# A change to a kernel

A Trainium2 kernel in raw Bass. Each change is traced through the code before it is run; then its result is given, and at the end why.

## The inputs

From the reference program:

~~~python
kernel_name = 'mk_xattn_ffn_d1_seqx_r8_4145a1'
~~~

The reference program's inputs, by name, type and shape:

~~~text
x: float32 [4, 256, 256]
ctx_512: float32 [4, 256, 64]
L0_xattn_Wq: float32 [64, 64]
L0_xattn_Wk: float32 [64, 64]
L0_xattn_gamma_raw: float32 []
L0_ffn_router_w: float32 [32, 256]
L0_ffn_router_b: float32 [32]
L0_ffn_gate_w: float32 [32, 192, 256]
L0_ffn_up_w: float32 [32, 192, 256]
L0_ffn_down_w: float32 [32, 256, 192]
L0_ffn_shared_gate_w: float32 [192, 256]
L0_ffn_shared_up_w: float32 [192, 256]
L0_ffn_shared_down_w: float32 [256, 192]
~~~

## The kernel

This version passes the check below. Parts that the changes do not touch are left out, as marked.

~~~python
import concourse.bass as bass
from concourse import mybir
from contextlib import ExitStack
P = 128
NB, N, H, DC = 4, 256, 256, 64
TOK = NB * N
NJ = TOK // P
E, I, TOPK = 32, 192, 4
KTH = int(N * 0.3)
EPS = 1e-5
ROUTE_SCALE = 1.8
SIM_SCALE = 1.0 / 16.0
KH = H // P
IC = I // 2
GU = 2 * I
XW = H + E
MAX_TILES = E + (TOK * TOPK - E) // P
UNROLL = 4
LEAD = 3
GROUPS = -(-MAX_TILES // UNROLL)
NCOL = 72
assert NCOL >= GROUPS * UNROLL + 2 + LEAD and NCOL % 4 == 0
ROWS = TOK + P
NEG = -3.0e38
WGRP = 4
def build(nc, x, ctx_t, wqk, gamma, router_w, router_b, w_gu, w_down, ws_gu, ws_down, out):
    f32, f16 = mybir.dt.float32, mybir.dt.float16
    i32, u32 = mybir.dt.int32, mybir.dt.uint32
    ALU = mybir.AluOpType
    ACT = mybir.ActivationFunctionType
    AX = mybir.AxisListType.X
    rows_dram = nc.dram_tensor("token_rows", (ROWS, XW), f32, kind="Internal").ap()
    acc_dram = [nc.dram_tensor(f"acc{a}", (ROWS, H), f32, kind="Internal").ap() for a in range(2)]
    ctx = ExitStack()
    with ctx:
        def sb(name, shape, dt=f32):
            return ctx.enter_context(nc.sbuf_tensor(name, shape, dt))
        def sem(name):
            return ctx.enter_context(nc.semaphore(name))
        wgu_sb = sb("wgu_sb", [P, E, KH * GU])
        wd_sb = sb("wd_sb", [IC, E, 2 * H])
        wsgu_sb = sb("wsgu_sb", [P, KH * GU])
        wsd_sb = sb("wsd_sb", [IC, 2 * H])
        rw_sb = sb("rw_sb", [P, KH * E])
        rb_sb = sb("rb_sb", [P, E])
        x_sb = sb("x_sb", [P, NJ, H])
        xg_sb = x_sb[:, 0:5, :].rearrange("p j h -> p (j h)")[:, 0:4 * XW].rearrange("p (u w) -> p u w", u=4)
        arena = sb("arena", [P, 4864])
        ctx_sb = arena[0:DC, 0:1024]
        qt_sb = arena[0:DC, 1024:2048]
        kt_sb = arena[0:DC, 2048:3072]
        s_sb = arena[:, 3072:3584].rearrange("p (i n) -> p i n", i=2)
        sig_sb = arena[:, 3584:4096].rearrange("p (i n) -> p i n", i=2)
        a_sb = arena[:, 4096:4608].rearrange("p (i n) -> p i n", i=2)
        onehot = arena[:, 0:512].bitcast(f16).rearrange("p (c e) -> p c e", e=E)
        prod = arena[:, 512:1536].rearrange("p (c e) -> p c e", e=E)
        slot_oh = arena[:, 1536:3584].bitcast(f16).rearrange("p (c s) -> p c s", s=P)
        tile_oh = arena[:, 3584:3584 + 16 * NCOL].bitcast(f16).rearrange("p (c t) -> p c t", t=NCOL)
        work_sb = sb("work_sb", [P, 2, N])
        wqk_sb = sb("wqk_sb", [DC, 2 * DC])
        xn_sb = sb("xn_sb", [P, 2, H])
        xt_sb = sb("xt_sb", [P, 2, KH * P])
        sg_sb = sb("sg_sb", [P, 2, I])
        h_sb = sb("h_sb", [P, 2, I])
        iota_i = h_sb[:, 0, 0:P].bitcast(i32)
        ht_sb = sb("ht_sb", [IC, 2, 2 * P])
        y_sb = sb("y_sb", [P, 2, H])
        gu_cp = sb("gu_cp", [P, GU])
        ident = sb("ident", [P, P])
        zero_sb = sb("zero_sb", [P, XW])
        ones_f = sb("ones_f", [P, E])
        ones_h = sb("ones_h", [P, P], f16)
        before_h = sb("before_h", [P, P], f16)
        iota_f = sb("iota_f", [P, P])
        iota_h = sb("iota_h", [P, P], f16)
        pidx_i = sb("pidx_i", [P, NJ], i32)
        tok1 = sb("tok1", [P, NJ])
        pad_row = sb("pad_row", [P, 1])
        pidx = sb("pidx", [P, 1])
# ... lines 80 to 86 left out
        r2 = sb("r2", [P, 5, 2])
        m8 = sb("m8", [P, 2, 8])
# ... lines 89 to 97 left out
        ntl = work_sb[:, 0, 0:4 * E].rearrange("p (n e) -> p n e", e=E)
        srank = work_sb[:, 1, :].rearrange("p (j e) -> p j e", e=E)
# ... lines 100 to 102 left out
        ecol = sb("ecol", [P, 1])
        ediag = sb("ediag", [P, NCOL], f16)
        etile = sb("etile", [P, NCOL])
        etile_i = sb("etile_i", [P, NCOL], i32)
        tmp_t = sb("tmp_t", [P, NCOL])
        slot_row = sb("slot_row", [P, NCOL], i32)
        ring_row = sb("ring_row", [P, 2, 7], i32)
        groups_i = sb("groups_i", [P, 2], i32)
        zero_i = sb("zero_i", [P, 1], i32)
        wjunk = sb("wjunk", [P, E])
        wslot = sb("wslot", [P, UNROLL])
        pk = [ctx.enter_context(nc.psum_tensor(f"pk{n}", [P, 512], f32)) for n in range(8)]
        l_ctx, l_x, l_gam, l_rt, l_ws = sem("l_ctx"), sem("l_x"), sem("l_gam"), sem("l_rt"), sem("l_ws")
        l_w = [sem(f"l_w{n}") for n in range(2 * E // WGRP)]
        c_pool, c_dve, c_ready = sem("c_pool"), sem("c_dve"), sem("c_ready")
        qk_mm, qk_ev = sem("qk_mm"), sem("qk_ev")
        sim_mm, sim_ev, masked = sem("sim_mm"), sem("sim_ev"), sem("masked")
        gam_rdy, st1_rdy, pre_rdy, pool_ch = sem("gam_rdy"), sem("st1_rdy"), sem("pre_rdy"), sem("pool_ch")
        chain_k = [sem(f"chain_k{i}") for i in range(2)]
        dve_ch = sem("dve_ch")
        at_mm, x1_rdy, st2_rdy, xn_rdy = sem("at_mm"), sem("x1_rdy"), sem("st2_rdy"), sem("xn_rdy")
        xnt_mm, xnt_ev, lg_mm, lg_ev = sem("xnt_mm"), sem("xnt_ev"), sem("lg_mm"), sem("lg_ev")
        sgu_mm, sgu_ev, sh_rdy, sht_mm, sht_ev = sem("sgu_mm"), sem("sgu_ev"), sem("sh_rdy"), sem("sht_mm"), sem("sht_ev")
        sy_mm, sy_ev, sacc = sem("sy_mm"), sem("sy_ev"), sem("sacc")
        d_rows = [sem(f"d_rows{i}") for i in range(2)]
        d_acc = [sem(f"d_acc{i}") for i in range(2)]
        d_zero, d_comb = sem("d_zero"), sem("d_comb")
        v_rdy, ex_rdy, comb_rdy, oh_rdy, rank_mm = sem("v_rdy"), sem("ex_rdy"), sem("comb_rdy"), sem("oh_rdy"), sem("rank_mm")
        ed_rdy, et_mm, slots_rdy, soh_rdy, toh_rdy, tab_mm = (sem(n) for n in ("ed_rdy", "et_mm", "slots_rdy", "soh_rdy", "toh_rdy", "tab_mm"))
        tab_rdy = sem("tab_rdy")
        g_done = [sem(f"g_done{u}") for u in range(UNROLL)]
# ... lines 134 to 136 left out
        sc_done = [sem(f"sc_done{a}") for a in range(2)]
# ... lines 138 to 144 left out
        def _(sp):
            sp.dma_start(ctx_sb, ctx_t).then_inc(l_ctx, 16)
            sp.dma_start(wqk_sb[:, :], wqk).then_inc(l_ctx, 16)
            sp.dma_start(x_sb[:, :, :], x.rearrange("(j p) h -> p j h", p=P)).then_inc(l_x, 16)
            sp.dma_start(wsgu_sb[:, :], ws_gu).then_inc(l_ws, 16)
            sp.dma_start(wsd_sb[:, :], ws_down).then_inc(l_ws, 16)
            for n in range(E // WGRP):
                e0 = n * WGRP
                sp.dma_start(wgu_sb[:, e0:e0 + WGRP, :], w_gu[:, e0:e0 + WGRP, :]).then_inc(l_w[2 * n], 16)
                sp.dma_start(wd_sb[:, e0:e0 + WGRP, :], w_down[:, e0:e0 + WGRP, :]).then_inc(l_w[2 * n + 1], 16)
            sp.wait_ge(c_ready, 1)
            sp.dma_start(rows_dram[TOK:ROWS, :], zero_sb[:, :]).then_inc(d_zero, 16)
            for j in range(NJ):
                sp.dma_start(acc_dram[1][j * P:(j + 1) * P, :], zero_sb[:, 0:H]).then_inc(d_zero, 16)
            for b in range(NB):
                for i in range(2):
                    r0 = (2 * b + i) * P
                    sp.wait_ge(xn_rdy, 2 * b + i + 1)
                    sp.dma_start(rows_dram[r0:r0 + P, 0:H], xn_sb[:, i, :]).then_inc(d_rows[i], 16)
                for i in range(2):
                    r0 = (2 * b + i) * P
                    sp.wait_ge(sacc, 2 * b + i + 1)
                    sp.dma_start(acc_dram[0][r0:r0 + P, :], y_sb[:, i, :]).then_inc(d_acc[i], 16)
            sp.wait_ge(scattered, 1)
            sp.wait_ge(experts_end, 1)
            for b in range(NB):
                for a in range(2):
                    sp.dma_start(fin[:, a, 2 * b:2 * b + 2, :],
                                 acc_dram[a][b * N:(b + 1) * N, :].rearrange("(j p) h -> p j h", p=P)).then_inc(f_ld[b], 16)
            for b in range(NB):
                sp.wait_ge(f_add, b + 1)
                sp.dma_start(out[b * N:(b + 1) * N, :].rearrange("(j p) h -> p j h", p=P),
                             fin[:, 0, 2 * b:2 * b + 2, :]).then_inc(f_st, 16)
            sp.wait_ge(f_st, 16 * NB)
        @block.gpsimd
        def _(pool):
            pool.memset(zero_sb[:, :], 0.0).then_inc(c_ready, 1)
            pool.memset(half[:, :], -0.5).then_inc(c_pool, 1)
            pool.memset(ident[:, :], 0.0).then_inc(c_pool, 1)
            pool.memset(ones_h[:, :], 1.0).then_inc(c_pool, 1)
            pool.memset(ones_f[:, :], 1.0).then_inc(c_pool, 1)
            pool.memset(zero_i[:, :], 0).then_inc(c_pool, 1)
            pool.iota(iota_i, [[1, P]], base=0, channel_multiplier=0).then_inc(c_pool, 1)
            pool.iota(pidx_i[:, :], [[P, NJ]], base=0, channel_multiplier=1).then_inc(c_pool, 1)
            pool.wait_ge(c_ready, 1)
            for a in range(2):
                pool.dma_start(acc_dram[a][TOK:ROWS, :], zero_sb[:, 0:H]).then_inc(sc_done[a], 16)
            pool.wait_ge(c_pool, 7)
            pool.affine_select(out=ident[:, :], in_=ident[:, :], compare_op=ALU.not_equal, fill=1.0, base=0,
                               pattern=[[-1, P]], channel_multiplier=1).then_inc(c_pool, 1)
            pool.affine_select(out=before_h[:, :], in_=ones_h[:, :], compare_op=ALU.is_gt, fill=0.0, base=0,
                               pattern=[[1, P]], channel_multiplier=-1).then_inc(c_pool, 1)
            pool.tensor_copy(iota_f[:, :], iota_i).then_inc(c_pool, 1)
            pool.tensor_copy(iota_h[:, :], iota_i).then_inc(c_pool, 1)
            pool.tensor_copy(pidx[:, :], pidx_i[:, 0:1]).then_inc(c_pool, 1)
            pool.tensor_scalar(tok1[:, :], pidx_i[:, :], 1.0, None, ALU.add).then_inc(c_pool, 1)
            pool.tensor_scalar(pad_row[:, :], pidx_i[:, 0:1], float(TOK + 1), None, ALU.add).then_inc(c_pool, 1)
            pool.wait_ge(gam_rdy, 1)
            pool.tensor_scalar(gam[:, 2:3], gam[:, 1:2], -1.0, 1.0, ALU.mult, ALU.add).then_inc(c_pool, 1)
            pool.tensor_scalar(gam[:, 3:4], gam[:, 1:2], 0.5, None, ALU.mult).then_inc(c_pool, 1)
            pool.wait_ge(c_pool, 16)
            chain = [0]
            def link(ins):
                chain[0] += 1
                ins.then_inc(pool_ch, 1)
                pool.wait_ge(pool_ch, chain[0])
            def rstd(t, mean, var, n):
                link(pool.tensor_scalar(t[:, 0, :], var, EPS, None, ALU.add))
                link(pool.tensor_tensor(out=t[:, 1, :], in0=t[:, 0, :], in1=half[:, 0:1].to_broadcast([P, n]), op=ALU.pow))
                link(pool.tensor_tensor(out=t[:, 2, :], in0=t[:, 1, :], in1=t[:, 1, :], op=ALU.mult))
                link(pool.tensor_tensor(out=t[:, 3, :], in0=t[:, 2, :], in1=t[:, 0, :], op=ALU.mult))
                link(pool.tensor_scalar(t[:, 2, :], t[:, 3, :], -0.5, 1.5, ALU.mult, ALU.add))
                link(pool.tensor_scalar(t[:, 4, :], mean, -1.0, None, ALU.mult))
                link(pool.tensor_tensor(out=t[:, 1, :], in0=t[:, 1, :], in1=t[:, 2, :], op=ALU.mult))
# ... lines 219 to 223 left out
            for j in range(NJ):
                pool.tensor_scalar(x_sb[:, j, :], x_sb[:, j, :], r1[:, 2, j:j + 1], r1[:, 3, j:j + 1],
                                   ALU.mult, ALU.add).then_inc(pre_rdy, 1)
            for b in range(NB):
                pool.wait_ge(st2_rdy, b + 1)
                rstd(r2, mv2[:, :, 0], mv2[:, :, 1], 2)
                for i in range(2):
                    if b:
                        pool.wait_ge(xnt_mm, 2 * b - 1 + i)
                        pool.wait_ge(d_rows[i], 16 * b)
                    pool.tensor_scalar(xn_sb[:, i, :], x_sb[:, 2 * b + i, :], r2[:, 4, i:i + 1], r2[:, 1, i:i + 1],
                                       ALU.add, ALU.mult).then_inc(xn_rdy, 1)
                for i in range(2):
                    n = 2 * b + i
                    pool.wait_ge(sgu_ev, n + 1)
                    if n >= 2:
                        pool.wait_ge(sht_mm, n - 1)
                    link(pool.tensor_tensor(out=h_sb[:, i, :], in0=gu_cp[:, 0:I], in1=sg_sb[:, 0, :], op=ALU.mult))
                    pool.tensor_tensor(out=h_sb[:, i, :], in0=h_sb[:, i, :], in1=gu_cp[:, I:GU], op=ALU.mult).then_inc(sh_rdy, 1)
                for i in range(2):
                    n = 2 * b + i
                    pool.wait_ge(sy_ev, n + 1)
                    pool.tensor_tensor(out=y_sb[:, i, :], in0=y_sb[:, i, :], in1=x_sb[:, n, :], op=ALU.add).then_inc(sacc, 1)
            pool.wait_ge(slots_rdy, 1)
            for c in range(NJ * TOPK):
                last = pool.tensor_scalar(tile_oh[:, c, :], iota_h[:, 0:NCOL], sl_p[:, 1, c:c + 1],
                                          tok1[:, c // TOPK:c // TOPK + 1], ALU.is_equal, ALU.mult)
            last.then_inc(toh_rdy, 1)
            def gather(rows, u):
                pool.indirect_dma_start(xg_sb[:, u, :], None, rows_dram,
                                        bass.IndirectOffsetOnAxis(ap=rows.bitcast(u32), axis=0)).then_inc(g_done[u], 16)
            pool.wait_ge(d_zero, 16 * (NJ + 1))
            pool.wait_ge(d_comb, 16)
            for i in range(2):
                pool.wait_ge(d_rows[i], 16 * NB)
                pool.wait_ge(d_acc[i], 16 * NB)
            pool.wait_ge(tab_rdy, 1)
            for t in range(LEAD + 2):
                if t >= UNROLL:
                    pool.wait_ge(t_mm, t - UNROLL + 1)
                    pool.wait_ge(w_rdy, t - UNROLL + 1)
                gather(slot_row[:, t:t + 1], t % UNROLL)
            groups = pool.value_load(groups_i[0:1, 1:2], min_val=1, max_val=GROUPS)
            with pool.Fori(0, GROUPS) as g:
                with pool.If(g < groups):
                    for k in range(UNROLL):
                        h, v = k // 2, (k + 5) % UNROLL
                        if k % 2 == 0:
                            pool.wait_ge(t_mm, g * UNROLL + k + 3)
                            pool.tensor_tensor(out=ring_row[:, h, :], in0=slot_row[:, bass.ds(g * UNROLL + k, 7)],
                                               in1=zero_i[:, :].to_broadcast([P, 7]), op=ALU.add).then_inc(row_cp, 1)
                        pool.wait_ge(t_mm, g * UNROLL + k + 2)
                        pool.wait_ge(w_rdy, g * UNROLL + k + 2)
# ... lines 277 to 279 left out
                        pool.wait_ge(y_ev, g * UNROLL + k + 2)
                        pool.wait_ge(sc_done[k % 2], g * (8 * UNROLL) + 16 + 16 * (k // 2))
                        pool.sem_inc(issued, 1)
                        pool.wait_ge(row_cp, 1)
                        pool.indirect_dma_start(acc_dram[k % 2],
                                                bass.IndirectOffsetOnAxis(ap=ring_row[:, h, k % 2:k % 2 + 1].bitcast(u32), axis=0),
                                                y_sb[:, k % 2, :], None, compute_op=ALU.add).then_inc(sc_done[k % 2], 16)
                        if k % 2:
                            pool.sem_clear(row_cp)
            for a in range(2):
                pool.wait_ge(sc_done[a], groups * (8 * UNROLL) + 16)
            pool.sem_inc(scattered, 1)
            for u in range(UNROLL):
                pool.wait_ge(g_done[u], groups * 16 + (32 if u == 0 else 16))
        @block.scalar
        def _(act):
# ... lines 296 to 298 left out
            act.wait_ge(l_gam, 16)
            act.activation(gam[:, 1:2], gam[:, 0:1], ACT.Sigmoid).then_inc(gam_rdy, 1)
            def qk_copy(hf):
                for m, dst in enumerate((qt_sb, kt_sb)):
                    act.wait_ge(qk_mm, 2 * hf + m + 1)
                    act.activation(dst[:, hf * 512:(hf + 1) * 512], pk[4 + 2 * hf + m][0:DC, :], ACT.Copy).then_inc(qk_ev, 1)
            def sims(b):
                for i in range(2):
                    act.wait_ge(sim_mm, 2 * b + i + 1)
                    if b:
                        act.wait_ge(masked, 2 * b - 1 + i)
                    act.activation(s_sb[:, i, :], pk[1 + i][:, 0:N], ACT.Copy).then_inc(sim_ev, 1)
                    act.activation(sig_sb[:, i, :], pk[1 + i][:, 0:N], ACT.Sigmoid, scale=SIM_SCALE).then_inc(sim_ev, 1)
            qk_copy(0)
            sims(0)
            qk_copy(1)
            for b in range(NB):
                if b + 1 < NB:
                    sims(b + 1)
                for i in range(2):
                    n = 2 * b + i
                    act.wait_ge(xnt_mm, n + 1)
                    if n >= 2:
                        act.wait_ge(sgu_mm, n - 1)
                    act.activation(xt_sb[:, i, :], pk[4][:, 0:KH * P], ACT.Copy).then_inc(xnt_ev, 1)
                for i in range(2):
                    n = 2 * b + i
                    act.wait_ge(sgu_mm, n + 1)
                    if n:
                        act.wait_ge(sh_rdy, n)
                    act.activation(sg_sb[:, 0, :], pk[6][:, 0:I], ACT.Sigmoid)
                    act.activation(gu_cp[:, :], pk[6][:, 0:GU], ACT.Copy).then_inc(sgu_ev, 1)
                for i in range(2):
                    n = 2 * b + i
                    act.wait_ge(sht_mm, n + 1)
                    act.activation(ht_sb[:, i, :], pk[7][0:IC, 0:2 * P], ACT.Copy).then_inc(sht_ev, 1)
                    act.wait_ge(sy_mm, n + 1)
                    if b:
                        act.wait_ge(d_acc[i], 16 * b)
                    act.activation(y_sb[:, i, :], pk[7][:, 2 * P:2 * P + H], ACT.Copy).then_inc(sy_ev, 1)
            act.wait_ge(v_rdy, 1)
            act.activation(ex[:, :, :], ex[:, :, :], ACT.Exp).then_inc(ex_rdy, 1)
            act.wait_ge(comb_rdy, 1)
            act.dma_start(rows_dram[0:TOK, H:XW].rearrange("(j p) e -> p j e", p=P), comb[:, :, :]).then_inc(d_comb, 16)
            act.preload_act_table(ACT.Silu)
            for t in range(2):
                act.wait_ge(g_mm, t + 1)
                act.activation(sg_sb[:, t, :], pk[2 + t][:, 0:I], ACT.Silu).then_inc(g_silu, 1)
            act.wait_ge(ht_mm, 1)
            act.activation(ht_sb[:, 0, :], pk[4][0:IC, 0:2 * P], ACT.Copy).then_inc(ht_ev, 1)
            act.sem_inc(y_ev, 1)
            groups = act.value_load(groups_i[0:1, 1:2], min_val=1, max_val=GROUPS)
            with act.Fori(0, GROUPS) as g:
                with act.If(g < groups):
                    for k in range(UNROLL):
                        act.wait_ge(g_mm, g * UNROLL + k + 3)
                        act.wait_ge(h_rdy, g * UNROLL + k + 1)
                        act.activation(sg_sb[:, k % 2, :], pk[2 + k % 2][:, 0:I], ACT.Silu).then_inc(g_silu, 1)
                        act.wait_ge(ht_mm, g * UNROLL + k + 2)
                        act.activation(ht_sb[:, (k + 1) % 2, :], pk[4 + (k + 1) % 2][0:IC, 0:2 * P], ACT.Copy).then_inc(ht_ev, 1)
                        act.wait_ge(y_mm, g * UNROLL + k + 1)
                        act.wait_ge(w_rdy, g * UNROLL + k + 1)
                        if k < 2:
                            act.wait_ge(sc_done[k % 2], g * (8 * UNROLL) + 16)
                        else:
                            act.wait_ge(sc_done[k % 2], g * (8 * UNROLL) + 32)
                        act.activation(y_sb[:, k % 2, :], pk[6 + k % 2][:, 0:H], ACT.Copy, scale=wslot[:, k:k + 1]).then_inc(y_ev, 1)
        @block.vector
        def _(dve):
# ... lines 368 to 377 left out
            def link(ins):
                chain[0] += 1
                ins.then_inc(dve_ch, 1)
                dve.wait_ge(dve_ch, chain[0])
            def step(i, make):
                if count[i]:
                    dve.wait_ge(chain_k[i], count[i])
                count[i] += 1
                make().then_inc(chain_k[i], 1)
            def x1(b):
                dve.wait_ge(at_mm, b + 1)
                dve.wait_ge(pre_rdy, 2 * b + 2)
                dve.wait_ge(c_pool, 16)
                for i in range(2):
                    j = 2 * b + i
                    last = dve.scalar_tensor_tensor(out=x_sb[:, j, :], in0=pk[3][:, i * N:(i + 1) * N], scalar=gam[:, 3:4],
                                                    in1=x_sb[:, j, :], op0=ALU.mult, op1=ALU.add)
                chain[0] += 1
                last.then_inc(dve_ch, 1)
                dve.wait_ge(dve_ch, chain[0])
                if b:
                    dve.wait_ge(xn_rdy, 2 * b)
                for i in range(2):
                    last = dve.bn_stats(st2[:, i, :], x_sb[:, 2 * b + i, :])
                link(last)
                for i in range(2):
                    last = dve.bn_aggr(mv2[:, i, :], st2[:, i, :])
                last.then_inc(st2_rdy, 1)
            def router(b):
                dve.wait_ge(lg_mm, 2 * b + 2)
                dve.wait_ge(l_rt, 32)
                chain[0] += 1
                dve.tensor_tensor(out=lg_sb[:, :, :], in0=pk[5][:, 0:2 * E].rearrange("p (i e) -> p i e", i=2),
                                  in1=rb_sb[:, :].rearrange("p (o e) -> p o e", o=1).to_broadcast([P, 2, E]),
                                  op=ALU.add).then_inc(dve_ch, 1)
                dve.wait_ge(dve_ch, chain[0])
                for i in range(2):
                    last = dve.max(v8[:, 2 * b + i, :], lg_sb[:, i, :])
                chain[0] += 1
                last.then_inc(dve_ch, 1)
                dve.wait_ge(dve_ch, chain[0])
                for i in range(2):
                    last = dve.max_index(i8[:, 2 * b + i, :], v8[:, 2 * b + i, :], lg_sb[:, i, :])
                last.then_inc(lg_ev, 1)
            full = (KTH - 1) // 8
            for b in range(NB):
                for r in range(full + 1):
                    for i in range(2):
                        if r == 0:
                            dve.wait_ge(sim_ev, 4 * b + 2 * i + 1)
                            src = s_sb[:, i, :]
                        else:
                            src = work_sb[:, i, :]
                        step(i, lambda: dve.max(m8[:, i, :], src))
                    if r < full:
                        for i in range(2):
                            src = s_sb[:, i, :] if r == 0 else work_sb[:, i, :]
                            step(i, lambda: dve.match_replace(out=work_sb[:, i, :], in_to_replace=m8[:, i, :],
                                                              in_values=src, imm_value=NEG))
                    if b and r == 3:
                        x1(b - 1)
                    if b and r == 8:
                        router(b - 1)
                kth = (KTH - 1) % 8
                for i in range(2):
                    dve.wait_ge(chain_k[i], count[i])
                    dve.wait_ge(sim_ev, 4 * b + 2 * i + 2)
                    if b:
                        dve.wait_ge(at_mm, b)
                    dve.scalar_tensor_tensor(out=a_sb[:, i, :], in0=s_sb[:, i, :], scalar=m8[:, i, kth:kth + 1],
                                             in1=sig_sb[:, i, :], op0=ALU.is_ge, op1=ALU.mult).then_inc(masked, 1)
            dve.wait_ge(masked, 2 * NB)
            x1(NB - 1)
            router(NB - 1)
            dve.wait_ge(lg_ev, NB)
            dve.tensor_tensor(out=ex[:, :, :], in0=v8[:, :, 0:TOPK], in1=v8[:, :, 0:1].to_broadcast([P, NJ, TOPK]),
                              op=ALU.subtract).then_inc(v_rdy, 1)
# ... lines 455 to 466 left out
            link(dve.tensor_tensor(out=prod, in0=onehot, in1=rw_b, op=ALU.mult))
            dve.tensor_reduce(comb[:, :, :], prod.rearrange("p (j k) e -> p j e k", k=TOPK), axis=AX, op=ALU.add).then_inc(comb_rdy, 1)
            dve.wait_ge(rank_mm, 1)
            link(dve.tensor_scalar(cnt_i[:, 0, :], pk[0][:, NJ * E:NJ * E + E], float(P - 1), None, ALU.add))
# ... lines 471 to 482 left out
                                   in0=onehot.rearrange("p (j k) e -> p j k e", k=TOPK), in1=srank_b, op=ALU.mult))
            link(dve.reduce_sum(sl_f[:, :], prod, axis=AX))
            link(dve.tensor_copy(sl_i[:, 0, :], sl_f[:, :]))
            dve.tensor_scalar(sl_i[:, 1, :], sl_i[:, 0, :], P - 1, None, ALU.bitwise_and)
            link(dve.tensor_scalar(sl_i[:, 2, :], sl_i[:, 0, :], 7, None, ALU.logical_shift_right))
            dve.tensor_copy(sl_p[:, :, :], sl_i[:, 1:3, :]).then_inc(slots_rdy, 1)
            link(dve.tensor_scalar(wjunk[:, :], ntl[:, 1, :], pidx[:, 0:1], 0.0, ALU.is_le, ALU.add, accum_out=ecol[:, :]))
            dve.tensor_scalar(ediag[:, :], ident[:, 0:NCOL], ecol[:, 0:1], None, ALU.mult).then_inc(ed_rdy, 1)
            dve.wait_ge(slots_rdy, 1)
            for c in range(NJ * TOPK):
                last = dve.tensor_scalar(slot_oh[:, c, :], iota_h[:, :], sl_p[:, 0, c:c + 1], None, ALU.is_equal)
            last.then_inc(soh_rdy, 1)
            dve.wait_ge(et_mm, 1)
# ... lines 496 to 499 left out
            dve.scalar_tensor_tensor(out=slot_row[:, :], in0=pk[1][:, 0:NCOL], scalar=-1.0, in1=tmp_t[:, :],
                                     op0=ALU.add, op1=ALU.add).then_inc(tab_rdy, 1)
            def weights_of(expert_col, u):
                dve.scalar_tensor_tensor(out=srank[:, u, :], in0=iota_f[:, 0:E], scalar=expert_col,
                                         in1=xg_sb[:, u, H:XW], op0=ALU.is_equal, op1=ALU.mult,
                                         accum_out=wslot[:, u:u + 1]).then_inc(w_rdy, 1)
            def rows_out(k):
                dve.tensor_copy(xt_sb[:, k % 2, :], pk[k % 2][:, 0:KH * P]).then_inc(t_ev, 1)
            def gated(k):
                dve.tensor_tensor(out=h_sb[:, k % 2, :], in0=pk[2 + k % 2][:, I:GU], in1=sg_sb[:, k % 2, :],
                                  op=ALU.mult).then_inc(h_rdy, 1)
            groups = dve.value_load(groups_i[0:1, 1:2], min_val=1, max_val=GROUPS)
            for t in range(3):
# ... lines 513 to 531 left out
            for b in range(NB):
                dve.wait_ge(f_ld[b], 32)
                dve.tensor_tensor(out=fin[:, 0, 2 * b:2 * b + 2, :], in0=fin[:, 0, 2 * b:2 * b + 2, :],
                                  in1=fin[:, 1, 2 * b:2 * b + 2, :], op=ALU.add).then_inc(f_add, 1)
        @block.tensor
        def _(pe):
            pe.wait_ge(l_ctx, 32)
            def qk(hf):
                for m in range(2):
                    pe.matmul(pk[4 + 2 * hf + m][0:DC, :], wqk_sb[:, m * DC:(m + 1) * DC], ctx_sb[:, hf * 512:(hf + 1) * 512],
                              start=True, stop=True).then_inc(qk_mm, 1)
            def sims(b):
                pe.wait_ge(qk_ev, 2 * (b // 2) + 2)
                for i in range(2):
                    if b:
                        pe.wait_ge(sim_ev, 4 * (b - 1) + 2 * i + 2)
                    r0 = (2 * b + i) * P
                    pe.matmul(pk[1 + i][:, 0:N], qt_sb[:, r0:r0 + P], kt_sb[:, b * N:(b + 1) * N],
                              start=True, stop=True).then_inc(sim_mm, 1)
            qk(0)
            sims(0)
            qk(1)
            pe.wait_ge(c_pool, 16)
            pe.wait_ge(qk_ev, 4)
            for b in range(NB):
                if b + 1 < NB:
                    sims(b + 1)
                pe.wait_ge(masked, 2 * b + 2)
                if b:
                    pe.wait_ge(st2_rdy, b)
# ... lines 562 to 568 left out
                for i in range(2):
                    n = 2 * b + i
                    pe.wait_ge(xn_rdy, n + 1)
                    if n:
                        pe.wait_ge(xnt_ev, n)
                    for c in range(KH):
                        last = pe.transpose(pk[4][:, c * P:(c + 1) * P], xn_sb[:, i, c * P:(c + 1) * P], ident[:, :])
                    last.then_inc(xnt_mm, 1)
                if b:
                    pe.wait_ge(lg_ev, b)
                pe.wait_ge(l_rt, 32)
                for i in range(2):
                    pe.wait_ge(xnt_ev, 2 * b + i + 1)
# ... lines 582 to 586 left out
                for i in range(2):
                    n = 2 * b + i
                    if n:
                        pe.wait_ge(sgu_ev, n)
                    for c in range(KH):
                        last = pe.matmul(pk[6][:, 0:GU], xt_sb[:, i, c * P:(c + 1) * P], wsgu_sb[:, c * GU:(c + 1) * GU],
                                         start=c == 0, stop=c == KH - 1)
                    last.then_inc(sgu_mm, 1)
                for i in range(2):
                    n = 2 * b + i
                    pe.wait_ge(sh_rdy, n + 1)
                    if n:
                        pe.wait_ge(sy_ev, n)
                    for c in range(2):
                        last = pe.transpose(pk[7][0:IC, c * P:(c + 1) * P], h_sb[:, i, c * IC:(c + 1) * IC], ident[:, :])
                    last.then_inc(sht_mm, 1)
                    pe.wait_ge(sht_ev, n + 1)
                    for c in range(2):
                        last = pe.matmul(pk[7][:, 2 * P:2 * P + H], ht_sb[:, i, c * P:(c + 1) * P], wsd_sb[:, c * H:(c + 1) * H],
                                         start=c == 0, stop=c == 1)
                    last.then_inc(sy_mm, 1)
            pe.wait_ge(oh_rdy, 1)
            oh = onehot.rearrange("p (j k) e -> p j k e", k=TOPK)
            for k in range(TOPK):
                pe.matmul(pk[0][:, 0:NJ * E], before_h[:, :], oh[:, :, k, :], start=k == 0, stop=False, skip_group_check=True)
            for j in range(NJ):
# ... lines 613 to 617 left out
            pe.wait_ge(ed_rdy, 1)
            pe.matmul(pk[2][:, 0:NCOL], ones_h[:, :], ediag[:, :], start=True, stop=True).then_inc(et_mm, 1)
            pe.wait_ge(soh_rdy, 1)
            pe.wait_ge(toh_rdy, 1)
# ... lines 622 to 624 left out
            for s in l_w:
                pe.wait_ge(s, 16)
            def rows_t(k, u):
                for c in range(KH):
                    last = pe.transpose(pk[k % 2][:, c * P:(c + 1) * P], xg_sb[:, u, c * P:(c + 1) * P], ident[:, :])
                last.then_inc(t_mm, 1)
            def gate_up(k, e):
                for c in range(KH):
                    last = pe.matmul(pk[2 + k % 2][:, 0:GU], xt_sb[:, k % 2, c * P:(c + 1) * P],
                                     wgu_sb[:, bass.ds(e, 1), c * GU:(c + 1) * GU], start=c == 0, stop=c == KH - 1)
                last.then_inc(g_mm, 1)
            def h_t(k):
                for c in range(2):
                    last = pe.transpose(pk[4 + k % 2][0:IC, c * P:(c + 1) * P], h_sb[:, k % 2, c * IC:(c + 1) * IC], ident[:, :])
                last.then_inc(ht_mm, 1)
            def down(k, e):
                for c in range(2):
                    last = pe.matmul(pk[6 + k % 2][:, 0:H], ht_sb[:, k % 2, c * P:(c + 1) * P],
                                     wd_sb[:, bass.ds(e, 1), c * H:(c + 1) * H], start=c == 0, stop=c == 1)
                last.then_inc(y_mm, 1)
            def expert(t):
                return pe.value_load(etile_i[0:1, t:t + 1] if isinstance(t, int) else etile_i[0:1, bass.ds(t, 1)], min_val=0, max_val=E - 1)
# ... lines 647 to 675 left out
def kernel(x, ctx_512, L0_xattn_Wq, L0_xattn_Wk, L0_xattn_gamma_raw, L0_ffn_router_w, L0_ffn_router_b,
# ... lines 677 to 681 left out
    def chunks(w, k):
        return np.ascontiguousarray(w.T.reshape(-1, k, w.shape[0]).transpose(1, 0, 2).reshape(k, -1))
# ... lines 684 to 700 left out
    args = [nc.dram_tensor(n, a.shape, mb.dt.from_np(a.dtype), kind="ExternalInput").ap() for n, a in arrays.items()]
    out = nc.dram_tensor("out_dram", (TOK, H), mb.dt.float32, kind="ExternalOutput").ap()
# ... lines 703 to 706 left out
~~~

## The check

Each version is built for the chip and then run in the instruction-level simulator with its race detector on. The run must end, and the outputs must be finite and agree with the reference within bounds. A version can fail by a data race, a semaphore race, a deadlock, NaN or inf, wrong values, a read of memory that it has not written, or a refusal by the build. The simulator fills memory that was never written with NaN and refuses most reads of bytes that still belong to an earlier tile.

## Change 1, to the kernel above

~~~diff
--- before.py
+++ after.py
@@ -45,11 +45,11 @@
         rb_sb = sb("rb_sb", [P, E])
         x_sb = sb("x_sb", [P, NJ, H])
         xg_sb = x_sb[:, 0:5, :].rearrange("p j h -> p (j h)")[:, 0:4 * XW].rearrange("p (u w) -> p u w", u=4)
-        arena = sb("arena", [P, 4864])
+        arena = sb("arena", [P, 3584 + 16 * NCOL])
         ctx_sb = arena[0:DC, 0:1024]
         qt_sb = arena[0:DC, 1024:2048]
         kt_sb = arena[0:DC, 2048:3072]
-        s_sb = arena[:, 3072:3584].rearrange("p (i n) -> p i n", i=2)
+        s_sb = [wgu_sb[:, E - 1, 0:2 * N].rearrange("p (i n) -> p i n", i=2), arena[:, 3072:3584].rearrange("p (i n) -> p i n", i=2)]
         sig_sb = arena[:, 3584:4096].rearrange("p (i n) -> p i n", i=2)
         a_sb = arena[:, 4096:4608].rearrange("p (i n) -> p i n", i=2)
         onehot = arena[:, 0:512].bitcast(f16).rearrange("p (c e) -> p c e", e=E)
@@ -65,9 +65,10 @@
         iota_i = h_sb[:, 0, 0:P].bitcast(i32)
         ht_sb = sb("ht_sb", [IC, 2, 2 * P])
         y_sb = sb("y_sb", [P, 2, H])
-        gu_cp = sb("gu_cp", [P, GU])
+        xn_of = [xn_sb, y_sb]
+        gu_cp = sb("gu_cp", [P, 2, GU])
+        zero_sb = gu_cp[:, 1, 0:XW]
         ident = sb("ident", [P, P])
-        zero_sb = sb("zero_sb", [P, XW])
         ones_f = sb("ones_f", [P, E])
         ones_h = sb("ones_h", [P, P], f16)
         before_h = sb("before_h", [P, P], f16)
@@ -109,22 +110,21 @@
         ring_row = sb("ring_row", [P, 2, 7], i32)
         groups_i = sb("groups_i", [P, 2], i32)
         zero_i = sb("zero_i", [P, 1], i32)
-        wjunk = sb("wjunk", [P, E])
         wslot = sb("wslot", [P, UNROLL])
         pk = [ctx.enter_context(nc.psum_tensor(f"pk{n}", [P, 512], f32)) for n in range(8)]
         l_ctx, l_x, l_gam, l_rt, l_ws = sem("l_ctx"), sem("l_x"), sem("l_gam"), sem("l_rt"), sem("l_ws")
         l_w = [sem(f"l_w{n}") for n in range(2 * E // WGRP)]
         c_pool, c_dve, c_ready = sem("c_pool"), sem("c_dve"), sem("c_ready")
         qk_mm, qk_ev = sem("qk_mm"), sem("qk_ev")
-        sim_mm, sim_ev, masked = sem("sim_mm"), sem("sim_ev"), sem("masked")
+        sim_mm, sim_ev, sig_ev, masked = sem("sim_mm"), sem("sim_ev"), sem("sig_ev"), sem("masked")
         gam_rdy, st1_rdy, pre_rdy, pool_ch = sem("gam_rdy"), sem("st1_rdy"), sem("pre_rdy"), sem("pool_ch")
         chain_k = [sem(f"chain_k{i}") for i in range(2)]
         dve_ch = sem("dve_ch")
         at_mm, x1_rdy, st2_rdy, xn_rdy = sem("at_mm"), sem("x1_rdy"), sem("st2_rdy"), sem("xn_rdy")
         xnt_mm, xnt_ev, lg_mm, lg_ev = sem("xnt_mm"), sem("xnt_ev"), sem("lg_mm"), sem("lg_ev")
         sgu_mm, sgu_ev, sh_rdy, sht_mm, sht_ev = sem("sgu_mm"), sem("sgu_ev"), sem("sh_rdy"), sem("sht_mm"), sem("sht_ev")
-        sy_mm, sy_ev, sacc = sem("sy_mm"), sem("sy_ev"), sem("sacc")
-        d_rows = [sem(f"d_rows{i}") for i in range(2)]
+        sy_mm, sy_ev = sem("sy_mm"), sem("sy_ev")
+        d_rows = [[sem(f"d_rows{b}{i}") for i in range(2)] for b in range(2)]
         d_acc = [sem(f"d_acc{i}") for i in range(2)]
         d_zero, d_comb = sem("d_zero"), sem("d_comb")
         v_rdy, ex_rdy, comb_rdy, oh_rdy, rank_mm = sem("v_rdy"), sem("ex_rdy"), sem("comb_rdy"), sem("oh_rdy"), sem("rank_mm")
@@ -148,23 +148,25 @@
             sp.dma_start(x_sb[:, :, :], x.rearrange("(j p) h -> p j h", p=P)).then_inc(l_x, 16)
             sp.dma_start(wsgu_sb[:, :], ws_gu).then_inc(l_ws, 16)
             sp.dma_start(wsd_sb[:, :], ws_down).then_inc(l_ws, 16)
-            for n in range(E // WGRP):
-                e0 = n * WGRP
-                sp.dma_start(wgu_sb[:, e0:e0 + WGRP, :], w_gu[:, e0:e0 + WGRP, :]).then_inc(l_w[2 * n], 16)
-                sp.dma_start(wd_sb[:, e0:e0 + WGRP, :], w_down[:, e0:e0 + WGRP, :]).then_inc(l_w[2 * n + 1], 16)
             sp.wait_ge(c_ready, 1)
-            sp.dma_start(rows_dram[TOK:ROWS, :], zero_sb[:, :]).then_inc(d_zero, 16)
+            sp.dma_start(rows_dram[TOK:ROWS, :], zero_sb).then_inc(d_zero, 16)
             for j in range(NJ):
-                sp.dma_start(acc_dram[1][j * P:(j + 1) * P, :], zero_sb[:, 0:H]).then_inc(d_zero, 16)
+                sp.dma_start(acc_dram[1][j * P:(j + 1) * P, :], gu_cp[:, 1, 0:H]).then_inc(d_zero, 16)
             for b in range(NB):
-                for i in range(2):
-                    r0 = (2 * b + i) * P
-                    sp.wait_ge(xn_rdy, 2 * b + i + 1)
-                    sp.dma_start(rows_dram[r0:r0 + P, 0:H], xn_sb[:, i, :]).then_inc(d_rows[i], 16)
-                for i in range(2):
-                    r0 = (2 * b + i) * P
-                    sp.wait_ge(sacc, 2 * b + i + 1)
-                    sp.dma_start(acc_dram[0][r0:r0 + P, :], y_sb[:, i, :]).then_inc(d_acc[i], 16)
+                for n in (2 * b, 2 * b + 1):
+                    e0 = n * WGRP
+                    if n == E // WGRP - 1:
+                        sp.wait_ge(masked, 2 * NB - 2)
+                    sp.dma_start(wgu_sb[:, e0:e0 + WGRP, :], w_gu[:, e0:e0 + WGRP, :]).then_inc(l_w[2 * n], 16)
+                    sp.dma_start(wd_sb[:, e0:e0 + WGRP, :], w_down[:, e0:e0 + WGRP, :]).then_inc(l_w[2 * n + 1], 16)
+                for i in range(2):
+                    n = 2 * b + i
+                    sp.wait_ge(xn_rdy, n + 1)
+                    sp.dma_start(rows_dram[n * P:(n + 1) * P, 0:H], xn_of[b % 2][:, i, :]).then_inc(d_rows[b % 2][i], 16)
+                for i in range(2):
+                    n = 2 * b + i
+                    sp.wait_ge(sy_ev, n + 1)
+                    sp.dma_start(acc_dram[0][n * P:(n + 1) * P, :], x_sb[:, n, :]).then_inc(d_acc[i], 16)
             sp.wait_ge(scattered, 1)
             sp.wait_ge(experts_end, 1)
             for b in range(NB):
@@ -178,7 +180,7 @@
             sp.wait_ge(f_st, 16 * NB)
         @block.gpsimd
         def _(pool):
-            pool.memset(zero_sb[:, :], 0.0).then_inc(c_ready, 1)
+            pool.memset(zero_sb, 0.0).then_inc(c_ready, 1)
             pool.memset(half[:, :], -0.5).then_inc(c_pool, 1)
             pool.memset(ident[:, :], 0.0).then_inc(c_pool, 1)
             pool.memset(ones_h[:, :], 1.0).then_inc(c_pool, 1)
@@ -188,7 +190,7 @@
             pool.iota(pidx_i[:, :], [[P, NJ]], base=0, channel_multiplier=1).then_inc(c_pool, 1)
             pool.wait_ge(c_ready, 1)
             for a in range(2):
-                pool.dma_start(acc_dram[a][TOK:ROWS, :], zero_sb[:, 0:H]).then_inc(sc_done[a], 16)
+                pool.dma_start(acc_dram[a][TOK:ROWS, :], gu_cp[:, 1, 0:H]).then_inc(sc_done[a], 16)
             pool.wait_ge(c_pool, 7)
             pool.affine_select(out=ident[:, :], in_=ident[:, :], compare_op=ALU.not_equal, fill=1.0, base=0,
                                pattern=[[-1, P]], channel_multiplier=1).then_inc(c_pool, 1)
@@ -228,22 +230,18 @@
                 pool.wait_ge(st2_rdy, b + 1)
                 rstd(r2, mv2[:, :, 0], mv2[:, :, 1], 2)
                 for i in range(2):
-                    if b:
-                        pool.wait_ge(xnt_mm, 2 * b - 1 + i)
-                        pool.wait_ge(d_rows[i], 16 * b)
-                    pool.tensor_scalar(xn_sb[:, i, :], x_sb[:, 2 * b + i, :], r2[:, 4, i:i + 1], r2[:, 1, i:i + 1],
+                    if b > 1:
+                        pool.wait_ge(xnt_mm, 2 * b - 3 + i)
+                        pool.wait_ge(d_rows[b % 2][i], 16 * (b // 2))
+                    pool.tensor_scalar(xn_of[b % 2][:, i, :], x_sb[:, 2 * b + i, :], r2[:, 4, i:i + 1], r2[:, 1, i:i + 1],
                                        ALU.add, ALU.mult).then_inc(xn_rdy, 1)
                 for i in range(2):
                     n = 2 * b + i
                     pool.wait_ge(sgu_ev, n + 1)
                     if n >= 2:
                         pool.wait_ge(sht_mm, n - 1)
-                    link(pool.tensor_tensor(out=h_sb[:, i, :], in0=gu_cp[:, 0:I], in1=sg_sb[:, 0, :], op=ALU.mult))
-                    pool.tensor_tensor(out=h_sb[:, i, :], in0=h_sb[:, i, :], in1=gu_cp[:, I:GU], op=ALU.mult).then_inc(sh_rdy, 1)
-                for i in range(2):
-                    n = 2 * b + i
-                    pool.wait_ge(sy_ev, n + 1)
-                    pool.tensor_tensor(out=y_sb[:, i, :], in0=y_sb[:, i, :], in1=x_sb[:, n, :], op=ALU.add).then_inc(sacc, 1)
+                    link(pool.tensor_tensor(out=h_sb[:, i, :], in0=gu_cp[:, i, 0:I], in1=sg_sb[:, i, :], op=ALU.mult))
+                    pool.tensor_tensor(out=h_sb[:, i, :], in0=h_sb[:, i, :], in1=gu_cp[:, i, I:GU], op=ALU.mult).then_inc(sh_rdy, 1)
             pool.wait_ge(slots_rdy, 1)
             for c in range(NJ * TOPK):
                 last = pool.tensor_scalar(tile_oh[:, c, :], iota_h[:, 0:NCOL], sl_p[:, 1, c:c + 1],
@@ -255,7 +253,8 @@
             pool.wait_ge(d_zero, 16 * (NJ + 1))
             pool.wait_ge(d_comb, 16)
             for i in range(2):
-                pool.wait_ge(d_rows[i], 16 * NB)
+                for b in range(2):
+                    pool.wait_ge(d_rows[b][i], 16 * (NB // 2))
                 pool.wait_ge(d_acc[i], 16 * NB)
             pool.wait_ge(tab_rdy, 1)
             for t in range(LEAD + 2):
@@ -302,40 +301,49 @@
                 for m, dst in enumerate((qt_sb, kt_sb)):
                     act.wait_ge(qk_mm, 2 * hf + m + 1)
                     act.activation(dst[:, hf * 512:(hf + 1) * 512], pk[4 + 2 * hf + m][0:DC, :], ACT.Copy).then_inc(qk_ev, 1)
-            def sims(b):
+            def sim_copy(b):
                 for i in range(2):
                     act.wait_ge(sim_mm, 2 * b + i + 1)
+                    if b > 1:
+                        act.wait_ge(masked, 2 * b - 3 + i)
+                    act.activation(s_sb[b % 2][:, i, :], pk[1 + i][:, 0:N], ACT.Copy).then_inc(sim_ev, 1)
+            def sim_sigmoid(b):
+                for i in range(2):
                     if b:
                         act.wait_ge(masked, 2 * b - 1 + i)
-                    act.activation(s_sb[:, i, :], pk[1 + i][:, 0:N], ACT.Copy).then_inc(sim_ev, 1)
-                    act.activation(sig_sb[:, i, :], pk[1 + i][:, 0:N], ACT.Sigmoid, scale=SIM_SCALE).then_inc(sim_ev, 1)
+                    act.activation(sig_sb[:, i, :], pk[1 + i][:, 0:N], ACT.Sigmoid, scale=SIM_SCALE).then_inc(sig_ev, 1)
             qk_copy(0)
-            sims(0)
+            sim_copy(0)
+            sim_sigmoid(0)
             qk_copy(1)
             for b in range(NB):
                 if b + 1 < NB:
-                    sims(b + 1)
+                    sim_copy(b + 1)
                 for i in range(2):
                     n = 2 * b + i
                     act.wait_ge(xnt_mm, n + 1)
                     if n >= 2:
                         act.wait_ge(sgu_mm, n - 1)
                     act.activation(xt_sb[:, i, :], pk[4][:, 0:KH * P], ACT.Copy).then_inc(xnt_ev, 1)
+                if b == 0:
+                    act.wait_ge(d_zero, 16 * (NJ + 1))
+                    for a in range(2):
+                        act.wait_ge(sc_done[a], 16)
                 for i in range(2):
                     n = 2 * b + i
                     act.wait_ge(sgu_mm, n + 1)
-                    if n:
-                        act.wait_ge(sh_rdy, n)
-                    act.activation(sg_sb[:, 0, :], pk[6][:, 0:I], ACT.Sigmoid)
-                    act.activation(gu_cp[:, :], pk[6][:, 0:GU], ACT.Copy).then_inc(sgu_ev, 1)
+                    if n >= 2:
+                        act.wait_ge(sh_rdy, n - 1)
+                    act.activation(sg_sb[:, i, :], pk[6][:, 0:I], ACT.Sigmoid)
+                    act.activation(gu_cp[:, i, :], pk[6][:, 0:GU], ACT.Copy).then_inc(sgu_ev, 1)
+                if b + 1 < NB:
+                    sim_sigmoid(b + 1)
                 for i in range(2):
                     n = 2 * b + i
                     act.wait_ge(sht_mm, n + 1)
                     act.activation(ht_sb[:, i, :], pk[7][0:IC, 0:2 * P], ACT.Copy).then_inc(sht_ev, 1)
                     act.wait_ge(sy_mm, n + 1)
-                    if b:
-                        act.wait_ge(d_acc[i], 16 * b)
-                    act.activation(y_sb[:, i, :], pk[7][:, 2 * P:2 * P + H], ACT.Copy).then_inc(sy_ev, 1)
+                    act.activation(x_sb[:, n, :], pk[7][:, 2 * P:2 * P + H], ACT.Copy).then_inc(sy_ev, 1)
             act.wait_ge(v_rdy, 1)
             act.activation(ex[:, :, :], ex[:, :, :], ACT.Exp).then_inc(ex_rdy, 1)
             act.wait_ge(comb_rdy, 1)
@@ -424,27 +432,29 @@
                 for r in range(full + 1):
                     for i in range(2):
                         if r == 0:
-                            dve.wait_ge(sim_ev, 4 * b + 2 * i + 1)
-                            src = s_sb[:, i, :]
+                            dve.wait_ge(sim_ev, 2 * b + i + 1)
+                            if b:
+                                dve.wait_ge(masked, 2 * b - 1 + i)
+                            src = s_sb[b % 2][:, i, :]
                         else:
                             src = work_sb[:, i, :]
                         step(i, lambda: dve.max(m8[:, i, :], src))
                     if r < full:
                         for i in range(2):
-                            src = s_sb[:, i, :] if r == 0 else work_sb[:, i, :]
+                            src = s_sb[b % 2][:, i, :] if r == 0 else work_sb[:, i, :]
                             step(i, lambda: dve.match_replace(out=work_sb[:, i, :], in_to_replace=m8[:, i, :],
                                                               in_values=src, imm_value=NEG))
-                    if b and r == 3:
+                    if b and r == 2:
                         x1(b - 1)
                     if b and r == 8:
                         router(b - 1)
                 kth = (KTH - 1) % 8
                 for i in range(2):
                     dve.wait_ge(chain_k[i], count[i])
-                    dve.wait_ge(sim_ev, 4 * b + 2 * i + 2)
+                    dve.wait_ge(sig_ev, 2 * b + i + 1)
                     if b:
                         dve.wait_ge(at_mm, b)
-                    dve.scalar_tensor_tensor(out=a_sb[:, i, :], in0=s_sb[:, i, :], scalar=m8[:, i, kth:kth + 1],
+                    dve.scalar_tensor_tensor(out=a_sb[:, i, :], in0=s_sb[b % 2][:, i, :], scalar=m8[:, i, kth:kth + 1],
                                              in1=sig_sb[:, i, :], op0=ALU.is_ge, op1=ALU.mult).then_inc(masked, 1)
             dve.wait_ge(masked, 2 * NB)
             x1(NB - 1)
@@ -486,7 +496,7 @@
             dve.tensor_scalar(sl_i[:, 1, :], sl_i[:, 0, :], P - 1, None, ALU.bitwise_and)
             link(dve.tensor_scalar(sl_i[:, 2, :], sl_i[:, 0, :], 7, None, ALU.logical_shift_right))
             dve.tensor_copy(sl_p[:, :, :], sl_i[:, 1:3, :]).then_inc(slots_rdy, 1)
-            link(dve.tensor_scalar(wjunk[:, :], ntl[:, 1, :], pidx[:, 0:1], 0.0, ALU.is_le, ALU.add, accum_out=ecol[:, :]))
+            link(dve.tensor_scalar(srank[:, 0, :], ntl[:, 1, :], pidx[:, 0:1], 0.0, ALU.is_le, ALU.add, accum_out=ecol[:, :]))
             dve.tensor_scalar(ediag[:, :], ident[:, 0:NCOL], ecol[:, 0:1], None, ALU.mult).then_inc(ed_rdy, 1)
             dve.wait_ge(slots_rdy, 1)
             for c in range(NJ * TOPK):
@@ -544,7 +554,7 @@
                 pe.wait_ge(qk_ev, 2 * (b // 2) + 2)
                 for i in range(2):
                     if b:
-                        pe.wait_ge(sim_ev, 4 * (b - 1) + 2 * i + 2)
+                        pe.wait_ge(sig_ev, 2 * b - 1 + i)
                     r0 = (2 * b + i) * P
                     pe.matmul(pk[1 + i][:, 0:N], qt_sb[:, r0:r0 + P], kt_sb[:, b * N:(b + 1) * N],
                               start=True, stop=True).then_inc(sim_mm, 1)
@@ -572,7 +582,7 @@
                     if n:
                         pe.wait_ge(xnt_ev, n)
                     for c in range(KH):
-                        last = pe.transpose(pk[4][:, c * P:(c + 1) * P], xn_sb[:, i, c * P:(c + 1) * P], ident[:, :])
+                        last = pe.transpose(pk[4][:, c * P:(c + 1) * P], xn_of[b % 2][:, i, c * P:(c + 1) * P], ident[:, :])
                     last.then_inc(xnt_mm, 1)
                 if b:
                     pe.wait_ge(lg_ev, b)
@@ -602,8 +612,9 @@
                     last.then_inc(sht_mm, 1)
                     pe.wait_ge(sht_ev, n + 1)
                     for c in range(2):
-                        last = pe.matmul(pk[7][:, 2 * P:2 * P + H], ht_sb[:, i, c * P:(c + 1) * P], wsd_sb[:, c * H:(c + 1) * H],
-                                         start=c == 0, stop=c == 1)
+                        pe.matmul(pk[7][:, 2 * P:2 * P + H], ht_sb[:, i, c * P:(c + 1) * P], wsd_sb[:, c * H:(c + 1) * H],
+                                  start=c == 0, stop=False)
+                    last = pe.matmul(pk[7][:, 2 * P:2 * P + H], ident[:, :], x_sb[:, n, :], start=False, stop=True)
                     last.then_inc(sy_mm, 1)
             pe.wait_ge(oh_rdy, 1)
             oh = onehot.rearrange("p (j k) e -> p j k e", k=TOPK)
~~~

### Trace

**Step 1. Inventory of the hunks.**
- `arena` shrinks to 3584 + 16*72 = 4736 columns. `s_sb` becomes a list: slot 0 in `wgu_sb[:, 31, 0:512]`, slot 1 in the old arena place.
- `xn_of = [xn_sb, y_sb]`; `gu_cp` gets two slots; `zero_sb` becomes a view of `gu_cp[:, 1, 0:288]`.
- `wjunk` goes; `sig_ev` is added; `sacc` goes; `d_rows` becomes two by two.
- SP: weight loads are spread over the batches, the last group behind `masked`. Row stores read `xn_of`, acc stores read `x_sb` after `sy_ev`.
- Pool: memset and tail DMAs use the new zero view; `xn` alternates buffers; `h` uses slot i; the residual add is removed; the final `d_rows` waits change.
- ACT: copy and sigmoid are split; zero waits appear at b == 0; `sg_sb` and `gu_cp` are slotted; y goes to `x_sb[:, n, :]`.
- DVE: new `sim_ev`/`sig_ev` counts, a `masked` wait, `x1` at r == 2, junk output in `srank[:, 0, :]`.
- PE: `sims` waits on `sig_ev`; transposes read `xn_of`; an identity matmul adds x into `pk[7]`.

**Step 2. Space and views.** `a_sb` ends at 4608 and `tile_oh` at 4736, both inside the arena. Per partition the change is -512 + 1536 - 1152 - 128 = -256 bytes. `wgu_sb` rows hold KH*GU = 768 columns, so 0:512 fits. GU = 384 holds XW = 288. Three semaphores are added and one removed.

**Step 3. Can the load of expert 31 overwrite live similarities?** Only n = 7 covers experts 28 to 31. It is in SP's b = 3 trip behind `sp.wait_ge(masked, 2 * NB - 2)`, which is 6. Slot 0 serves b = 0 and b = 2. The masking of b = 2 gives counts 5 and 6, and it is the last reader of each half. The maxima and replacements before it are covered by `dve.wait_ge(chain_k[i], count[i])`. Batch 3 uses the arena. SP's b = 0 to 3 issue n = 0..7, so all 16 `l_w` semaphores reach 16. Ordered.

**Step 4. Reuse of `s_sb` by ACT.** `sim_copy(2)` waits for masked 1 and 2, which is batch 0; `sim_copy(3)` waits for 3 and 4, which is batch 1. Batches 0 and 1 need no wait, as nothing earlier uses the slots. DVE reads after sim_ev 2b+i+1: 1, 2 for b = 0 and 7, 8 for b = 3, the exact count of copies.

**Step 5. Does `m8` lose its ordering?** Formerly the wait for a copy implied masking of the earlier batch. Copies now run ahead, so max at r == 0 could overwrite `m8` while the masking op reads it. The new `dve.wait_ge(masked, 2 * b - 1 + i)` gives 1, 2 at b = 1 and 5, 6 at b = 3: slot i of batch b-1. That covers it.

**Step 6. Sigmoid and PSUM banks 1 and 2.** `sim_sigmoid` has no `sim_mm` wait, but `sim_copy(b)` earlier in ACT's FIFO had one. `sig_sb` reuse waits for masked 2b-1+i, the earlier batch. PE's `sims(b)` waits for sig_ev 2b-1+i: at b = 1 counts 1 and 2, at b = 3 counts 5 and 6, the sigmoid of b-1 in the same bank. The copy precedes that sigmoid on the same queue. No bank is rewritten while it is read.

**Step 7. Is there a cycle?** ACT trip 0: `sim_copy(1)` needs sim_mm 3 and 4; PE's `sims(1)` needs sig_ev 1 and 2, given before the loop. ACT then needs xnt_mm 1, which needs xn_rdy 1, st2_rdy 1 and `x1(0)`, which DVE runs in b = 1 at r == 2. DVE gets there with sim_ev 3, 4 and masked 1, 2. `x1(0)` needs at_mm 1, which PE gives after masked 2. DVE's router(0) at r == 8 needs lg_mm 2, and PE reaches it after the copies into `xt_sb`. DVE's masking of batch 1 needs sig_ev 3 and 4, which ACT issues after sgu_mm 2; PE's shared gate matmul for batch 0 does not need that masking. PE's `sims(2)` follows in its next trip, needing sig_ev 3 and 4. Middle trip b = 2: sigmoid(3) needs masked 5, 6 and sgu_mm 6; PE got past masked 6 earlier in the same trip. Masking 2 needed sig_ev 5, 6 from ACT trip 1. Last trip: neither copy nor sigmoid is issued, and `x1(3)` comes after the DVE loop. The chain always moves forward.

**Step 8. Zeros inside `gu_cp[:, 1]`.** The memset raises c_ready; SP issues 1 + 8 DMAs on d_zero, Pool one on each `sc_done`. ACT at b == 0 waits for 144 and for 16 on each, the full totals at that time, so partial completions cannot stand in. The next `sc_done` increments are expert scatters, much later. SP issues the zero DMAs before any wait on compute, so ACT's wait ends. Any use of `zero_sb` in left-out lines cannot be checked.

**Step 9. `sg_sb` and `gu_cp` slots.** ACT at n >= 2 waits for sh_rdy n-1, the finished h of n-2, same slot. At n = 7 that is 6. Pool reads after sgu_ev n+1, attached to the second of two FIFO activations. `pk[6]` is rewritten after sgu_ev n. Consistent.

**Step 10. `xn_of`.** At b = 2 Pool waits for xnt_mm 1, 2 and `d_rows[0][i]` 16; at b = 3 for 3, 4 and `d_rows[1][i]` 16. These are the transposes and store of b-2. The final waits are 32 on each of four, matching two DMAs each. Can the expert phase overwrite `y_sb` early? Gathers follow all d_rows waits and ACT's y writes depend on gathered tiles through PE, so no. The old y writers of this phase are gone.

**Step 11. The residual in PSUM.** `ident` transposed times `x_sb[:, n, :]` is x itself, K = 128, 256 fp32 columns, both operands in SBUF. Flags: start at c = 0, then two accumulations on the same columns, stop at the end. The transposes into columns 0:256 come before that start, and the next ones wait for sy_ev n, so no `has_written` clear falls inside the group. x was written by `x1`, before st2_rdy and xn_rdy, which PE awaited. `last` is assigned by the identity matmul, so sy_mm covers all three.

**Step 12. ACT overwriting `x_sb[:, n, :]`.** Readers are bn_stats (before st2_rdy), Pool's xn (before xn_rdy) and the identity matmul (before sy_mm). The attention matmul is in partly left-out lines, but at_mm precedes `x1`. SP stores after sy_ev n+1. `xg_sb` aliases rows 0 to 4, and gathers wait for `d_acc[i]` 64, four stores each. The removed `d_acc` wait guarded a reused buffer; now each n has its own row.

**Step 13. Junk in `srank[:, 0, :]`.** The product reading `srank_b` is inside `link(...)`, and several linked ops follow it. `ntl` is in `work_sb[:, 0]`, disjoint. `weights_of` writes `srank` later, after this linked op. Values of `ecol` are unaffected.

**Step 14. Weighing.** No printed access lacks an order and no count misses. The riskiest new access is ACT's write of `gu_cp[:, 1]` over DMA-read zeros, closed by `act.wait_ge(d_zero, 16 * (NJ + 1))` and the `sc_done` waits; next is the load over `s_sb[0]`, closed by the masked wait of 6. Remaining doubt sits in left-out lines. The forecast is a pass.

Verdict before the run: it passes the check (chance of passing: 88 in 100).

### Result

The version passed the check.

## Why change 1 passed

A near version failed with a data race:

~~~text
RaceCondition: Single-core race (core 0)
WRITE(m8) without proper synchronization with prior op READ(m8) which is DVE instruction #55, but this WRITE is only synchronized with DVE instructions through #54.
Prior Instruction I-807 : DVE TensorScalarPtr wait:S[sig_ev]>=1 out=[dt.float32@arena_set+4096:[[4736, 128], [1, 256]]] in=[dt.float32@wgu_sb_set+23808:[[24576, 128], [1, 256]], dt.float32@m8_set+3:[[16, 128], [1, 1]], dt.float32@arena_set+3584:[[4736, 128], [1, 256]]] op0=AluOpType.is_ge reverse0=False op1=AluOpType.mult reverse1=False apply_transpose=False is_tensor_scalar_addr=False is_scalar_tensor_tensor=True is_tensor_tensor_scan=False negate_second_output=False  update:S[masked]++1
[cut]
~~~

From that version to this one:

~~~diff
--- before.py
+++ after.py
@@ -125,5 +125,5 @@
         sgu_mm, sgu_ev, sh_rdy, sht_mm, sht_ev = sem("sgu_mm"), sem("sgu_ev"), sem("sh_rdy"), sem("sht_mm"), sem("sht_ev")
         sy_mm, sy_ev = sem("sy_mm"), sem("sy_ev")
-        d_rows = [sem(f"d_rows{i}") for i in range(2)]
+        d_rows = [[sem(f"d_rows{b}{i}") for i in range(2)] for b in range(2)]
         d_acc = [sem(f"d_acc{i}") for i in range(2)]
         d_zero, d_comb = sem("d_zero"), sem("d_comb")
@@ -163,5 +163,5 @@
                     n = 2 * b + i
                     sp.wait_ge(xn_rdy, n + 1)
-                    sp.dma_start(rows_dram[n * P:(n + 1) * P, 0:H], xn_of[b % 2][:, i, :]).then_inc(d_rows[i], 16)
+                    sp.dma_start(rows_dram[n * P:(n + 1) * P, 0:H], xn_of[b % 2][:, i, :]).then_inc(d_rows[b % 2][i], 16)
                 for i in range(2):
                     n = 2 * b + i
@@ -233,5 +233,5 @@
                     if b > 1:
                         pool.wait_ge(xnt_mm, 2 * b - 3 + i)
-                        pool.wait_ge(d_rows[i], 16 * (b - 1))
+                        pool.wait_ge(d_rows[b % 2][i], 16 * (b // 2))
                     pool.tensor_scalar(xn_of[b % 2][:, i, :], x_sb[:, 2 * b + i, :], r2[:, 4, i:i + 1], r2[:, 1, i:i + 1],
                                        ALU.add, ALU.mult).then_inc(xn_rdy, 1)
@@ -254,5 +254,6 @@
             pool.wait_ge(d_comb, 16)
             for i in range(2):
-                pool.wait_ge(d_rows[i], 16 * NB)
+                for b in range(2):
+                    pool.wait_ge(d_rows[b][i], 16 * (NB // 2))
                 pool.wait_ge(d_acc[i], 16 * NB)
             pool.wait_ge(tab_rdy, 1)
@@ -433,4 +434,6 @@
                         if r == 0:
                             dve.wait_ge(sim_ev, 2 * b + i + 1)
+                            if b:
+                                dve.wait_ge(masked, 2 * b - 1 + i)
                             src = s_sb[b % 2][:, i, :]
                         else:
~~~

The weak place is `m8`. The masking `dve.scalar_tensor_tensor(... scalar=m8[:, i, kth:kth + 1] ...)` raises only `masked`, never `chain_k[i]`, so `step` does not cover it. In the kernel before the change, ACT waited for `masked` before each copy of a later batch, and DVE's wait on `sim_ev` carried that order. Now `sim_copy(1)` has no `masked` wait and `sim_copy(b)` waits only for batch b-2, so `sim_ev` says nothing about batch b-1.

The line that restores the order is `dve.wait_ge(masked, 2 * b - 1 + i)` at r == 0: 1 and 2 for b = 1, 5 and 6 for b = 3, each the masking of the same half one batch earlier. The near version lacks it. Its message names the write of `m8` against the read by #55, with synchronization only through #54. I-807 waits for `sig_ev` >= 1 and reads `m8_set+3`, which is batch 0, half 0, kth = 75 % 8 = 3. The unprinted writer is likely the first `dve.max` of batch 1.

The deciding rule comes from the message: DVE program order alone does not order this pair. The Trainium skill's Vector engine page likewise says that the drain is no data fence, though what it measures is read after write. Behaviour on a chip was not run.

The trace in hindsight. The forecast was right. Step 5 decided it: it asked whether early copies free `m8` too soon and closed this with the very line that the near version lacks. Step 14 ranked other accesses as riskiest and left `m8` out, although step 5 had treated it.

Step 8 is false in "before any wait on compute": `sp.wait_ge(c_ready, 1)` precedes the zero DMAs and waits for Pool's memset. The conclusion stands, since that memset waits for nothing printed. The other counts hold on recount, among them -256 bytes, 144 on `d_zero`, 32 on each `d_rows` and 64 on each `d_acc`.

Steps 8 and 12 leaned in part on left-out lines; the pass settles those doubts for the simulator only.

To carry over. When a producer on another engine is allowed to run a batch further ahead, list every buffer that its old wait ordered indirectly, including small same-engine scratch such as `m8`, and check that each rewrite is still ordered after the last reader, by waits or an explicit drain.
